# A change to a kernel

A Trainium2 kernel in raw Bass. Each change is traced through the code before it is run; then its result is given, and at the end why.

## The inputs

From the reference program:

~~~python
kernel_name = 'mk_prb_d1_jaxref_r4_2d4126'
~~~

The reference program's inputs, by name, type and shape:

~~~text
L0_attn_x: float32 [8, 512, 256]
L0_attn_W_q: float32 [256, 256]
L0_attn_b_q: float32 [256]
L0_attn_W_k: float32 [256, 256]
L0_attn_b_k: float32 [256]
L0_attn_W_v: float32 [256, 256]
L0_attn_b_v: float32 [256]
L0_attn_W_o: float32 [256, 256]
L0_attn_b_o: float32 [256]
L0_attn_rel_k_table: float32 [5, 16]
L0_attn_rel_v_table: float32 [5, 16]
L0_ffn_W_r: float32 [256, 256]
L0_ffn_W_k: float32 [256, 256]
L0_ffn_W_v: float32 [256, 256]
L0_ffn_mu_r: float32 [256]
L0_ffn_mu_k: float32 [256]
~~~

## The kernel

This version passes the check below. Parts that the changes do not touch are left out, as marked.

~~~python
from contextlib import ExitStack
import concourse.bass as bass
from concourse import mybir
F32 = mybir.dt.float32
F16 = mybir.dt.float16
ALU = mybir.AluOpType
ACT = mybir.ActivationFunctionType
P = 128
HEADS, HD = 16, 16
CH = 2
GROUP = 4
STEPS = 8
# ... lines 13 to 15 left out
M_UNIT = 64.0
MASKED = -1e30
EPS = 1e-5
ROOT_GUESS = 0x5F3759DF
NEWTON = 3
KEY_AT = [768, 0, 512, 384]
KEY_STEP = 384
HEAD_COLS = 1280
FILLS = [
    [(0, 0, 0)],
    [(0, 1, 0), (0, 3, 384)],
    [(1, 0, 0)],
    [(1, 1, 0), (1, 3, 384)],
    [(0, 2, 0), (1, 2, 256)],
]
# ... lines 31 to 39 stand in the diff
    ("k", 0, 1, 0, 1, [13, 15]),
    ("q", 1, 1, 1, 0, [16, 19]),
    ("heads", 3, -1, 1, 1, [21]),
# ... lines 43 to 58 stand in the diff
    ("ffn_v", 0, 1, 1, 0, [58, 59, 60, 61]),
    ("gate", 1, 1, 1, 1, [61, 62, 63, 63]),
]
BANK_OF = {(what, which): bank for what, which, _, _, bank, _ in JOBS}
class Batch:
    def __init__(self, offset, register=None):
        self.offset, self.register = offset, register
# ... lines 66 to 69 left out
    @property
    def parity(self):
# ... lines 72 to 77 stand in the diff
    def __init__(self, sem, n, first, unit=1):
        self.sem, self.n, self.first, self.unit = sem, n, first, unit
    def after(self, it, pos):
        fixed = (self.n * (it.offset - self.first[0]) + pos - self.first[1] + 1) * self.unit
        if it.register is None:
            return self.sem, max(fixed, 0)
        assert fixed > 0, "an event before the first, in the loop"
        return self.sem, it.register * (2 * self.n * self.unit) + fixed
    def happened(self, it, pos):
        return it.register is not None or (it.offset, pos) >= self.first
def rwkv_attention_block(nc, x, W_q, b_q, W_k, b_k, W_v, b_v, W_o, b_o, rel_k, rel_v, W_r, W_fk, W_fv,
                         mu_r, mu_k, out):
    BATCHES, SEQ, E = x.shape
    TB = SEQ // P
    NG = HEADS // GROUP
# ... lines 93 to 95 left out
    with ExitStack() as ctx:
        def sb(name, shape, dt=F32):
            return ctx.enter_context(nc.sbuf_tensor(name, shape, dt))
        def sem(name):
# ... lines 100 to 117 stand in the diff
        w_sum = [sb(f"w_sum{i}", [P, TB, E]) for i in range(2)]
        stats = sb("stats", [P, TB, 6])
# ... lines 120 to 122 left out
        xf = sb("xf", [P, CH, SEQ + 1])
        dx = sb("dx", [P, CH, SEQ])
        xr = sb("xr", [P, CH, SEQ])
        xk = dx
# ... lines 127 to 132 stand in the diff
        v_prev = [sb(f"v_prev{i}", [P, TB, E]) for i in range(2)]
        v_next = sb("v_next", [P, TB, E])
        ffn_act = sb("ffn_act", [P, CH, SEQ])
        gate = sb("gate", [P, TB, E])
# ... lines 137 to 142 stand in the diff
        m16 = [sb(f"m16_{g}", [P, GROUP, TB], F16) for g in range(NG)]
        mT = sb("mT", [HEADS, P], F16)
        band_arg = [sb(f"band_arg{g}", [P, 2, GROUP, TB]) for g in range(NG)]
# ... lines 146 to 154 left out
        y = sb("y", [P, TB, E])
        yT = sb("yT", [P, CH, SEQ])
        split_q = [nc.dram_tensor(f"split_q{c}", (2 * P, SEQ), F16, kind="Internal").ap() for c in range(CH)]
# ... lines 158 to 167 stand in the diff
        x_loaded = count("x_loaded", 1, (-2, 0), 16)
        ln_step = count("ln_step", 2, (-2, 0))
# ... lines 170 to 178 left out
        k_high = count("k_high", 2, (-1, 0))
        k_low = count("k_low", 2, (-1, 0))
# ... lines 181 to 187 stand in the diff
        v_shifted = count("v_shifted", 3, (-1, 0), 16)
        dx_made = count("dx_made", 2, (-1, 0))
# ... lines 190 to 192 left out
        ffn_k_taken = count("ffn_k_taken", 2, (-1, 0))
        gate_made = count("gate_made", 2, (-1, 0))
        gate_taken = count("gate_taken", 2, (-1, 0))
# ... lines 196 to 206 left out
        m_turned = count("m_turned", 4, (-1, 3))
        m_copied = count("m_copied", 4, (-1, 3))
# ... lines 209 to 215 stand in the diff
        band_step = count("band_step", 12, (0, 3))
        band_values = count("band_values", 4, (0, 1))
# ... lines 218 to 222 left out
        yT_stored = count("yT_stored", 2, (1, 0))
        o_made = count("o_made", 2, (1, 0))
# ... lines 225 to 231 stand in the diff
                if n < 0:
                    n, at = n + len(JOBS), at - 1
                what, _, ahead, pos, b, _ = JOBS[n]
# ... lines 235 to 249 left out
        def max_back(n):
            back = 1
            while MAX_BANK[n - back] != MAX_BANK[n]:
                back += 1
# ... lines 254 to 269 stand in the diff
                k_src = split_k[c][half * P:(half + 1) * P, :]
                sp.wait_ge(*split_stored[c].after(it, 3))
                sp.sem_inc(sp_waited, 1)
                if it.register is not None or it.offset >= 0:
                    sp.wait_ge(*scored.after(it, 10 * g + 9))
                both = "(h r) t -> r h t"
                sp.dma_start(q_stack[g][0:32, :, :], q_src.rearrange(both, r=32)).then_inc(stack_loaded[g].sem, 16)
                sp.dma_start(k_stack[g][0:32, :, :], k_src.rearrange(both, r=32)).then_inc(stack_loaded[g].sem, 16)
                sp.dma_start(k_stack[g][32:64, :, :], k_src.rearrange(both, r=32)).then_inc(stack_loaded[g].sem, 16)
# ... lines 279 to 285 stand in the diff
                        (kh, split_k, 0, k_high), (kl, split_k, 1, k_low))):
                    if n == 0 and (it.register is not None or it.offset >= 0):
                        for g in (2 * c, 2 * c + 1):
                            sp.wait_ge(*stack_loaded[g].after(it if g == 3 else it - 1, 5))
                            sp.sem_inc(sp_waited, 1)
                    sp.wait_ge(*ready.after(it, c))
                    sp.dma_start(dst[c].rearrange("(h l e) t -> h l e t", l=2, e=HD)[:, half, :, :],
                                 src[:, c, :]).then_inc(split_stored[c].sem, 16)
            def body(it):
                nxt, late = it + 1, it - 1
                if it.real(BATCHES):
                    load_stack(late, 3)
                if has_ln(it):
                    if it.register is not None or it.offset > -2:
                        sp.wait_ge(*ln_step.after(late, 0))
                        sp.sem_inc(sp_waited, 1)
                    if it.register is not None or it.offset >= 0:
                        sp.wait_ge(*residual_copied.after(late, 1))
                    ahead = it + 2
# ... lines 305 to 310 stand in the diff
                    store_split(it, 1)
                    load_stack(it, 1)
                if late.real(BATCHES):
                    for j in range(2):
                        sp.wait_ge(*summed.after(it, j))
                        at = late.index()
                        dst = (out_rows[bass.ds(at, 1)].rearrange("o p t e -> p (o t) e")
                               if it.register is not None else out_rows[at])
                        sp.dma_start(dst[:, 2 * j:2 * j + 2, :], w_sum[late.parity][:, 2 * j:2 * j + 2, :]).then_inc(out_stored[j].sem, 16)
                if nxt.real(BATCHES):
# ... lines 321 to 324 left out
                    sp.dma_start(prev[1:113, :, :], v_next[0:112, :, :]).then_inc(v_shifted.sem, 16)
                    sp.dma_start(prev[113:128, :, :], v_next[112:127, :, :]).then_inc(v_shifted.sem, 16)
                    sp.dma_start(prev[0:1, 1:TB, :], v_next[127:128, 0:TB - 1, :]).then_inc(v_shifted.sem, 16)
                    load_stack(it, 2)
            iterations(sp, body)
            for j in range(2):
# ... lines 331 to 344 stand in the diff
            pool.wait_ge(consts_ready, 3)
# ... lines 346 to 357 stand in the diff
            nc.gpsimd.memset(band_prod[:, 1, :, 0:1], 0.0).then_inc(consts_ready, 1)
# ... lines 359 to 364 stand in the diff
                    if s == 0 and it.real(BATCHES):
                        pool.wait_ge(*gate_taken.after(it - 1, 1))
                        pool.sem_inc(pool_waited, 1)
# ... lines 368 to 416 left out
                    if s == 7 and nxt.real(BATCHES):
                        pool.wait_ge(*gate_taken.after(it, 0))
                        pool.sem_inc(pool_waited, 1)
                        g2 = gate[:, 0:2, :]
# ... lines 421 to 435 stand in the diff
                                                pattern=[[0, 2], [1, P + 1]],
                                                channel_multiplier=-1).then_inc(probs_masked.sem, 1)
                    if s == 7 and nxt.real(BATCHES):
                        pool.wait_ge(*ffn_v_taken.after(it, 1))
                        w = w_sum[nxt.parity][:, 0:2, :]
                        nc.gpsimd.tensor_tensor(w, w, gate[:, 0:2, :], ALU.add).then_inc(ffn_added.sem, 1)
# ... lines 442 to 455 stand in the diff
                nc.scalar.activation(gate[:, 2 * j:2 * j + 2, :],
                                     spare[BANK_OF["gate", j]][:, :].rearrange("p (t n) -> p t n", t=2),
                                     ACT.Tanh, scale=0.5).then_inc(gate_taken.sem, 1)
            def body(it):
                nxt, late = it + 1, it - 1
                for s in range(STEPS):
                    for k in range(SLOTS):
                        n = SLOTS * s + k
                        if k == 0 and s in TAIL and (it + TAIL[s][0]).real(BATCHES):
                            at, g = it + TAIL[s][0], TAIL[s][1]
# ... lines 466 to 479 stand in the diff
                            act.wait_ge(*split_stored[c].after(late, 3))
                            nc.scalar.activation(qf[:, c, :], src[:, :], ACT.Identity, bias=cols[:, 0, c:c + 1])
                            nc.scalar.activation(qh[:, c, :], src[:, :], ACT.Identity,
                                                 bias=cols[:, 0, c:c + 1]).then_inc(q_taken.sem, 1)
                        if n in (16, 25) and nxt.real(BATCHES):
                            c = n // 25
                            act.wait_ge(*k_made.after(it, c))
                            act.wait_ge(*split_stored[c].after(late, 3))
# ... lines 488 to 515 stand in the diff
                        if n in (48, 54) and nxt.real(BATCHES):
                            c = (n - 48) // 6
                            act.wait_ge(*ffn_k_made.after(it, c))
                            act.wait_ge(*ffn_k_taken.after(late, c))
# ... lines 520 to 537 left out
                        if k in FILL_SLOT and it.real(BATCHES):
# ... lines 539 to 543 left out
                            if f == 4:
                                dst = probs[g % 2][:, i0:i0 + 2, KEY_AT[2]:KEY_AT[2] + 256]
                                src = fill_bank[b][:, :].rearrange("p (h w) -> p h w", h=2)
                            else:
                                h, j, _ = parts[0]
                                dst = probs[g % 2][:, i0 + h, KEY_AT[j]:KEY_AT[j] + 512]
                                src = fill_bank[b][:, :]
                            nc.scalar.activation(dst, src, ACT.Exp, scale=SCALE).then_inc(probs_made.sem, 1)
                if nxt.real(BATCHES):
                    take_gate(it, 1)
# ... lines 554 to 565 stand in the diff
                nc.vector.tensor_tensor(rows[0:1, 1 + n, :].rearrange(per_head, d=HD),
                                        b_k_row[:, :].rearrange(per_head, d=HD),
                                        rel_row[:, r, :].unsqueeze(1).to_broadcast([1, HEADS, HD]), ALU.add)
            nc.vector.tensor_scalar(rows[0:1, 4:6, :], mu_rows[:, :, :], -1.0, 1.0, ALU.mult,
                                    ALU.add).then_inc(rows_ready, 1)
            for r in range(3):
                nc.vector.tensor_tensor(v_bias[:, r, :].rearrange(per_head, d=HD),
# ... lines 573 to 581 stand in the diff
                dve.wait_ge(*heads_turned.after(at, g + 2))
# ... lines 583 to 638 left out
            def shift_band(it, s):
# ... lines 640 to 643 left out
                for n in range(2):
                    last = nc.vector.scalar_tensor_tensor(band_arg[g][:, n], m16[g][:, :, :], M_UNIT,
                                                          pair[:, :, n, :].rearrange("p t h -> p h t"),
                                                          ALU.mult, ALU.add)
                last.then_inc(band_shifted.sem, 1)
            def body(it):
                nxt, late = it + 1, it - 1
# ... lines 651 to 656 stand in the diff
                            (settle_max, shift_band)[k](it, s)
                        if n in (9, 62) and (it + n // 62).real(BATCHES):
                            at, j, pos = (it, 1, 0) if n == 9 else (nxt, 0, 1)
# ... lines 660 to 664 left out
                        if n in (17, 18, 19, 26, 27, 28) and nxt.real(BATCHES):
                            c, part = (n - 17) // 9, (n - 17) % 9
                            src = spare[BANK_OF["k", c]]
                            if part == 0:
                                dve.wait_ge(*k_high.after(it, c))
                                dve.wait_ge(*q_taken.after(it, c))
                                dve.wait_ge(*split_stored[c].after(late, 3))
# ... lines 672 to 678 stand in the diff
                                nc.vector.scalar_tensor_tensor(band_prod[:, 1, c, 1:SEQ], src[:, 0:SEQ - 1],
                                                               cols[:, 3, c:c + 1], qf[:, c, 1:SEQ],
                                                               ALU.add, ALU.mult).then_inc(k_taken.sem, 1)
                        if n in (11, 12, 13, 14) and nxt.real(BATCHES):
                            c = (n - 11) % 2
                            dst, row = (xr, 4) if n < 13 else (xk, 5)
# ... lines 685 to 690 left out
                        if n in (30, 31, 32, 46, 47, 48) and nxt.real(BATCHES):
                            j, r = (n - 30) // 16, (n - 30) % 16
                            src = spare[BANK_OF["v", j]][:, :].rearrange("p (t h d) -> p t h d", t=2, h=HEADS)
# ... lines 694 to 699 left out
                            dst = (v0[nxt.parity][:, ts, :, 0:HD],
                                   v_next[:, ts, :].rearrange("p t (h d) -> p t h d", d=HD),
                                   v_own[nxt.parity][:, ts, :].rearrange("p t (h d) -> p t h d", d=HD))[r]
                            bias = v_bias[:, r, :].rearrange("p (h d) -> p h d", d=HD).unsqueeze(1)
# ... lines 704 to 711 stand in the diff
                            nc.vector.tensor_tensor(w, w,
                                                    spare[BANK_OF["o", j]][:, :].rearrange("p (t n) -> p t n", t=2),
                                                    ALU.add).then_inc(summed.sem, 1)
# ... lines 715 to 717 left out
                            nc.vector.scalar_tensor_tensor(ffn_act[:, c, :], spare[BANK_OF["ffn_k", c]][:, :], 0.0,
                                                           ffn_act[:, c, :], ALU.max, ALU.mult).then_inc(ffn_k_taken.sem, 1)
                        if n in (33, 34, 36, 37) and has_ln(it):
# ... lines 721 to 723 left out
                            last = nc.vector.bn_stats(stats[:, t, :], x_nat[it.parity][:, t, :])
# ... lines 725 to 738 left out
                        if at.real(BATCHES):
                            g, i, qb = pair // 2, 2 * (pair % 2) + k // 4, TB - 1 - k % 4
                            width = P * (qb + 1)
                            dve.wait_ge(*max_scored.after(it, 8 * s + k))
                            dve.sem_inc(dve_waited, 1)
# ... lines 744 to 747 left out
            ln_aggr = count("ln_aggr", 1, (-2, 0))
# ... lines 749 to 771 stand in the diff
                token_blocks = dict(v=(w_v, xf, 1, v_made), o=(w_o, yT, 0, o_made), gate=(w_rT, xr, 0, gate_made),
                                    ffn_v=(w_fvT, ffn_act, 0, ffn_v_made))
# ... lines 774 to 804 left out
                elif what == "heads":
                    pe.wait_ge(*o_taken.after(of, which + 2))
                    for t in range(TB):
                        last = nc.tensor.transpose(dst[:, P * t:P * (t + 1)], oT[:, P * t:P * (t + 1)], ident[:, :])
# ... lines 809 to 814 left out
                elif what == "xf":
                    pe.wait_ge(*xn_made.after(late, 0))
                    for t in range(TB):
                        last = nc.tensor.transpose(dst[:, P * t:P * (t + 1)], xn[:, t, P * which:P * (which + 1)], ident[:, :])
                    last.then_inc(xn_turned.sem, 1)
                elif what == "yT":
                    pe.wait_ge(*y_made.after(late, 5))
# ... lines 822 to 839 stand in the diff
                            if pair % 2 == 0 and k == 0:
                                pe.wait_ge(*stack_loaded[g].after(at if g == 3 else at - 1, 5))
# ... lines 842 to 845 left out
                        if k in FILL_SLOT and it.real(BATCHES):
# ... lines 847 to 851 left out
                            for h, j, col in parts:
                                last = nc.tensor.matmul(fill_bank[b][:, col:col + SEQ - P * j],
                                                        k_stack[g][:, i0 + h, P * j:P * (j + 1)],
                                                        q_stack[g][:, i0 + h, P * j:SEQ], start=True, stop=True)
                            last.then_inc(scored.sem, 1)
                        at = it if s >= 2 else it - 1
                        if k in (2, 5) and at.real(BATCHES):
                            g = (s - 2) // 2 % NG
                            j = 2 * (s % 2) + (k - 2) // 3
                            if j == 0:
                                pe.wait_ge(*probs_masked.after(at, 2 * g + 1))
                                pe.wait_ge(*o_taken.after(at, g + 1))
                                if g == 0:
                                    pe.wait_ge(*v_stored.after(at - 1, 1))
                            for i in range(GROUP):
                                last = nc.tensor.matmul(o_bank[32 * i:32 * (i + 1), P * j:SEQ],
# ... lines 868 to 897 left out
~~~

## The check

Each version is built for the chip and then run in the instruction-level simulator with its race detector on. The run must end, and the outputs must be finite and agree with the reference within bounds. A version can fail by a data race, a semaphore race, a deadlock, NaN or inf, wrong values, a read of memory that it has not written, or a refusal by the build. The simulator fills memory that was never written with NaN and refuses most reads of bytes that still belong to an earlier tile.

## Change 1, to the kernel above

~~~diff
--- before.py
+++ after.py
@@ -31,9 +31,9 @@
 FILL_SLOT = {0: 0, 1: 1, 3: 2, 4: 3, 6: 4}
 MAX_BANK = [n % 3 for n in range(STEPS * SLOTS - 1)] + [1]
 JOBS = [
-    ("heads", 2, -1, 0, 0, [1]),
-    ("xf", 0, 1, 0, 1, [3]),
-    ("xf", 1, 1, 1, 0, [4]),
+    ("xf", 0, 1, 0, 1, [0]),
+    ("xf", 1, 1, 1, 1, [3]),
+    ("heads", 2, -1, 0, 0, [4]),
     ("ffn_v", 1, 0, 0, 1, [5, 6, 7, 8]),
     ("q", 0, 1, 0, 0, [9, 11]),
     ("m", 1, 0, 0, 1, [11]),
@@ -43,16 +43,17 @@
     ("k", 1, 1, 1, 0, [22, 24]),
     ("m", 2, 0, 1, 1, [25]),
     ("v", 0, 1, 0, 1, [27, 28, 29, 29]),
-    ("band", 0, 1, 0, 0, [29]),
-    ("yT", 0, -1, 0, 0, [31]),
+    ("pairs", 0, 1, 0, 0, [29]),
+    ("band", 0, 1, 0, 0, [31]),
+    ("yT", 0, -1, 0, 1, [33]),
     ("yT", 1, -1, 1, 0, [33]),
-    ("heads", 0, 0, 2, 1, [33]),
-    ("o", 0, -1, 0, 0, [35, 36, 37, 38]),
-    ("o", 1, -1, 1, 1, [39, 40, 41, 42]),
+    ("heads", 0, 0, 2, 1, [35]),
+    ("o", 0, -1, 0, 0, [36, 37, 38, 39]),
+    ("o", 1, -1, 1, 1, [40, 41, 42, 43]),
     ("m", 3, 0, 2, 0, [41]),
     ("v", 1, 1, 1, 0, [43, 44, 45, 45]),
     ("ffn_k", 0, 1, 0, 1, [46, 47]),
-    ("heads", 1, 0, 3, 0, [49]),
+    ("heads", 1, 0, 3, 0, [50]),
     ("ffn_k", 1, 1, 1, 1, [51, 53]),
     ("gate", 0, 1, 0, 0, [52, 54, 55, 56]),
     ("m", 0, 1, 3, 1, [58]),
@@ -72,6 +73,8 @@
         return self.offset % 2
     def real(self, batches):
         return self.register is not None or 0 <= self.offset < batches
+    def is_first(self, offset):
+        return self.register is None and self.offset == offset
     def index(self):
         return self.offset if self.register is None else self.register * 2 + self.offset
 class Count:
@@ -100,18 +103,14 @@
             return ctx.enter_context(nc.semaphore(name))
         w_q, w_k, w_v, w_o = (sb(f"w_{n}", [P, CH, E]) for n in "qkvo")
         w_rT, w_fkT, w_fvT = (sb(n, [P, CH, E]) for n in ("w_rT", "w_fkT", "w_fvT"))
-        rows = sb("rows", [1, 6, E])
         rel_row = sb("rel_row", [1, 3, HD])
-        b_k_row = sb("b_k_row", [1, E])
-        mu_rows = sb("mu_rows", [1, 2, E])
         cols = sb("cols", [P, 6, CH])
         rel_v_all = sb("rel_v_all", [P, 3, HD])
-        b_v_all = sb("b_v_all", [P, E])
         b_o_all = sb("b_o_all", [P, E])
         v_bias = sb("v_bias", [P, 3, E])
         ident = sb("ident", [P, P])
         ident16 = sb("ident16", [P, P], F16)
-        head_ones = sb("head_ones", [P, 8])
+        head_ones = sb("head_ones", [P, 32])
         one = sb("one", [1, 1])
         key_mask = sb("key_mask", [P, SEQ])
         x_nat = [sb(f"x_nat{i}", [P, TB, E]) for i in range(2)]
@@ -127,6 +126,7 @@
         qf = sb("qf", [P, CH, SEQ])
         qh, ql, kh, kl = (sb(n, [P, CH, SEQ], F16) for n in ("qh", "ql", "kh", "kl"))
         band_prod = sb("band_prod", [P, 2, CH, SEQ])
+        pair_rows = sb("pair_rows", [P, SEQ])
         band = [sb(f"band{i}", [P, TB, 2, HEADS]) for i in range(2)]
         v0 = [sb(f"v0_{i}", [P, TB, HEADS, 2 * HD]) for i in range(2)]
         v_own = [sb(f"v_own{i}", [P, TB, E]) for i in range(2)]
@@ -137,6 +137,11 @@
         q_stack = [sb(f"q_stack{g}", [P, GROUP, SEQ], F16) for g in range(NG)]
         k_stack = [sb(f"k_stack{g}", [P, GROUP, SEQ], F16) for g in range(NG)]
         probs = [sb(f"probs{i}", [P, GROUP, HEAD_COLS]) for i in range(2)]
+        staging = probs[1][:, :, :].rearrange("p h n -> p (h n)")
+        rows = staging[0:1, 0:6 * E].rearrange("p (r n) -> p r n", n=E)
+        b_k_row = staging[0:1, 6 * E:7 * E]
+        mu_rows = staging[0:1, 7 * E:9 * E].rearrange("p (r n) -> p r n", n=E)
+        b_v_all = staging[:, 9 * E:10 * E]
         spill = [sb(f"spill{i}", [P, SEQ], F16) for i in range(3)]
         mx = [sb(f"mx{g}", [P, GROUP, TB]) for g in range(NG)]
         beside = sb("beside", [P, TB, HEADS])
@@ -158,10 +163,12 @@
         split_k = [nc.dram_tensor(f"split_k{c}", (2 * P, SEQ), F16, kind="Internal").ap() for c in range(CH)]
         bank = [ctx.enter_context(nc.psum_tensor(f"bank{i}", [P, 512], F32)) for i in range(8)]
         max_bank, fill_bank, o_bank, spare = bank[0:3], bank[3:5], bank[5], bank[6:8]
-        weights_in, rows_in = sem("weights_in"), sem("rows_in")
+        weights_in = [sem(f"w_{n}_in") for n in ("q", "k", "v", "o", "ffn")]
+        rows_in = sem("rows_in")
         consts_ready, vconsts_ready, turned_weights, cols_made = (
             sem(n) for n in ("consts_ready", "vconsts_ready", "turned_weights", "cols_made"))
-        setup_taken, rows_ready = sem("setup_taken"), sem("rows_ready")
+        weights_taken, cols_taken, rows_ready, zeros_ready = (
+            sem(n) for n in ("weights_taken", "cols_taken", "rows_ready", "zeros_ready"))
         pool_waited, dve_waited, sp_waited = sem("pool_waited"), sem("dve_waited"), sem("sp_waited")
         def count(name, n, first, unit=1):
             return Count(sem(name), n, first, unit)
@@ -181,7 +188,9 @@
         k_taken = count("k_taken", 2, (-1, 0))
         split_stored = [count(f"split_stored{c}", 4, (-1, 0), 16) for c in range(CH)]
         stack_loaded = [count(f"stack_loaded{g}", 6, (0 if g == 3 else -1, 0), 16) for g in range(NG)]
-        band_summed = count("band_summed", 1, (-1, 0))
+        pairs_summed = count("pairs_summed", 1, (-1, 0))
+        pairs_taken = count("pairs_taken", 1, (-1, 0))
+        band_turned = count("band_turned", 1, (-1, 0))
         band_taken = count("band_taken", 1, (-1, 0))
         v_made = count("v_made", 2, (-1, 0))
         v_stored = count("v_stored", 2, (-1, 0))
@@ -209,7 +218,7 @@
         m_row = [count(f"m_row{g}", 1, (-1 if g == 0 else 0, 0), 16) for g in range(NG)]
         scored = count("scored", 40, (0, 0))
         probs_made = count("probs_made", 40, (0, 0))
-        diagonals_masked = count("diagonals_masked", 8, (0, 0))
+        diagonals_masked = count("diagonals_masked", 16, (0, 0))
         probs_masked = count("probs_masked", 8, (0, 0))
         o_added = count("o_added", 4, (0, 1))
         o_taken = count("o_taken", 4, (0, 2))
@@ -225,7 +234,7 @@
         summed = count("summed", 2, (1, 0))
         out_stored = [count(f"out_stored{j}", 1, (1, 0), 16) for j in range(2)]
         last_read = dict(heads=heads_taken, ffn_v=ffn_v_taken, xf=xf_stored, q=q_taken, m=m_copied, k=k_taken,
-                         band=band_taken, yT=yT_stored, v=v_stored, o=summed, ffn_k=ffn_k_taken, gate=gate_taken)
+                         pairs=pairs_taken, band=band_taken, yT=yT_stored, v=v_stored, o=summed, ffn_k=ffn_k_taken, gate=gate_taken)
         def spare_free(job, it):
             n, at, bank = job - 1, it, JOBS[job][4]
             while True:
@@ -254,16 +263,17 @@
             return back
         SETTLE = {1: (0, 1), 3: (0, 2), 5: (0, 3), 7: (1, 0)}
         TAIL = {0: (-1, 2), 2: (-1, 3), 4: (0, 0), 6: (0, 1)}
-        TAKE = (2, 22, 34, 50)
+        TAKE = (5, 22, 36, 51)
         BAND = {1: (-1, 3), 3: (0, 0), 5: (0, 1), 7: (0, 2)}
         block = ctx.enter_context(nc.Block())
         @block.sync
         def _(sp):
-            for src, dst in ((W_q, w_q), (W_k, w_k), (W_v, w_v), (W_o, w_o)):
-                sp.dma_start(dst[:, :, :], src.rearrange("(c p) n -> p c n", p=P)).then_inc(weights_in, 16)
-            for n, src in enumerate((W_r, W_fk, W_fv)):
-                sp.dma_start(probs[0][:, n, 0:CH * E].rearrange("p (c n) -> p c n", c=CH),
-                             src.rearrange("(c p) n -> p c n", p=P)).then_inc(weights_in, 16)
+            def load_weights():
+                for n, (src, dst) in enumerate(((W_q, w_q), (W_k, w_k), (W_v, w_v), (W_o, w_o))):
+                    sp.dma_start(dst[:, :, :], src.rearrange("(c p) n -> p c n", p=P)).then_inc(weights_in[n], 16)
+                for n, src in enumerate((W_r, W_fk, W_fv)):
+                    sp.dma_start(probs[0][:, n, 0:CH * E].rearrange("p (c n) -> p c n", c=CH),
+                                 src.rearrange("(c p) n -> p c n", p=P)).then_inc(weights_in[4], 16)
             def load_stack(it, g):
                 c, half = g // 2, g % 2
                 q_src = split_q[c][half * P:(half + 1) * P, :]
@@ -279,7 +289,7 @@
                 halves = q_src.rearrange("(h l e) t -> l e h t", l=2, e=HD)
                 sp.dma_start(q_stack[g][32:48, :, :], halves[1]).then_inc(stack_loaded[g].sem, 16)
                 sp.dma_start(q_stack[g][48:64, :, :], halves[0]).then_inc(stack_loaded[g].sem, 16)
-                sp.dma_start(q_stack[g][64:65, :, :], k_stack[g][65:66, :, :]).then_inc(stack_loaded[g].sem, 16)
+                sp.dma_start(q_stack[g][64:65, :, :], q_stack[g][65:66, :, :]).then_inc(stack_loaded[g].sem, 16)
             def store_split(it, c):
                 for n, (src, dst, half, ready) in enumerate((
                         (qh, split_q, 0, q_taken), (ql, split_q, 1, q_low),
@@ -305,6 +315,10 @@
                     where = ahead.offset if it.register is None else ahead.index() % BATCHES
                     sp.dma_start(x_nat[it.parity][:, :, :], x_rows[bass.ds(where, 1)].rearrange("o p t e -> p (o t) e")
                                  if it.register is not None else x_rows[where]).then_inc(x_loaded.sem, 16)
+                if it.is_first(-2):
+                    load_weights()
+                if it.is_first(-1):
+                    sp.wait_ge(zeros_ready, NG)
                 if nxt.real(BATCHES):
                     store_split(it, 0)
                     load_stack(it, 0)
@@ -331,14 +345,6 @@
                 sp.wait_ge(*out_stored[j].after(Batch(BATCHES), 0))
         @block.gpsimd
         def _(pool):
-            for part, src in ((rows[0:1, 0, :], b_q), (b_k_row[:, :], b_k), (mu_rows[0:1, 0, :], mu_r),
-                              (mu_rows[0:1, 1, :], mu_k)):
-                pool.dma_start(part, src.rearrange("(o n) -> o n", o=1)).then_inc(rows_in, 16)
-            pool.dma_start(rel_row[:, :, :], rel_k[0:3, :].rearrange("(o r) d -> o r d", o=1)).then_inc(rows_in, 16)
-            pool.dma_start(rel_v_all[:, :, :],
-                           rel_v[0:3, :].rearrange("(o r) d -> o r d", o=1).to_broadcast([P, 3, HD])).then_inc(rows_in, 16)
-            pool.dma_start(b_v_all[:, :], b_v.rearrange("(o n) -> o n", o=1).to_broadcast([P, E])).then_inc(rows_in, 16)
-            pool.dma_start(b_o_all[:, :], b_o.rearrange("(o n) -> o n", o=1).to_broadcast([P, E])).then_inc(rows_in, 16)
             nc.gpsimd.memset(ident[:, :], 0.0).then_inc(consts_ready, 1)
             nc.gpsimd.memset(head_ones[:, :], 1.0).then_inc(consts_ready, 1)
             nc.gpsimd.memset(key_mask[:, :], 0.0).then_inc(consts_ready, 1)
@@ -346,12 +352,12 @@
             nc.gpsimd.affine_select(out=ident[:, :], in_=ident[:, :], compare_op=ALU.not_equal, fill=1.0,
                                     base=0, pattern=[[-1, P]], channel_multiplier=1).then_inc(consts_ready, 1)
             nc.gpsimd.affine_select(out=head_ones[:, :], in_=head_ones[:, :], compare_op=ALU.is_ge, fill=0.0,
-                                    base=0, pattern=[[-HD, 8]], channel_multiplier=1).then_inc(consts_ready, 1)
+                                    base=0, pattern=[[-HD, 32]], channel_multiplier=1).then_inc(consts_ready, 1)
             nc.gpsimd.affine_select(out=key_mask[:, :], in_=key_mask[:, :], compare_op=ALU.is_ge, fill=MASKED,
                                     base=SEQ - P - 2, pattern=[[-1, SEQ]], channel_multiplier=1).then_inc(consts_ready, 1)
             pool.wait_ge(consts_ready, 6)
             nc.gpsimd.affine_select(out=head_ones[:, :], in_=head_ones[:, :], compare_op=ALU.is_ge, fill=0.0,
-                                    base=HD - 1, pattern=[[HD, 8]], channel_multiplier=-1).then_inc(consts_ready, 1)
+                                    base=HD - 1, pattern=[[HD, 32]], channel_multiplier=-1).then_inc(consts_ready, 1)
             nc.gpsimd.tensor_copy(ident16[:, :], ident[:, :]).then_inc(consts_ready, 1)
             nc.gpsimd.memset(one[:, :], 1.0).then_inc(consts_ready, 1)
             nc.gpsimd.memset(xf[:, :, 0:1], 0.0).then_inc(consts_ready, 1)
@@ -359,6 +365,10 @@
             for i in range(2):
                 nc.gpsimd.memset(v_prev[i][0:1, 0, :], 0.0).then_inc(consts_ready, 1)
                 nc.gpsimd.memset(v0[i][:, :, :, HD:2 * HD], 1.0).then_inc(consts_ready, 1)
+            pool.wait_ge(consts_ready, 15)
+            for g in range(NG):
+                nc.gpsimd.memset(q_stack[g][64:128, :, :].bitcast(F32), 0.0).then_inc(zeros_ready, 1)
+            pool.wait_ge(zeros_ready, NG)
             def body(it):
                 nxt = it + 1
                 for s in range(STEPS):
@@ -421,15 +431,16 @@
                         nc.gpsimd.tensor_scalar(g2, g2, 0.5, 0.5, ALU.mult, ALU.add).then_inc(gate_ready.sem, 1)
                     if it.real(BATCHES):
                         g, i0 = s // 2, 2 * (s % 2)
-                        pool.wait_ge(*probs_made.after(it, 5 * s + 4))
-                        pool.sem_inc(pool_waited, 1)
                         pr = probs[g % 2][:, i0:i0 + 2, :]
                         for h in range(2):
+                            pool.wait_ge(*probs_made.after(it, 5 * s + 2 * h + 1))
+                            pool.sem_inc(pool_waited, 1)
                             part = pr[:, h, 0:3 * KEY_STEP].rearrange("p (j w) -> p j w", w=KEY_STEP)[:, :, 0:P + 1]
-                            last = nc.gpsimd.affine_select(out=part, in_=part, compare_op=ALU.is_ge, fill=0.0, base=-2,
-                                                           pattern=[[0, 3], [1, P + 1]], channel_multiplier=-1)
-                        last.then_inc(diagonals_masked.sem, 1)
-                        pool.wait_ge(*diagonals_masked.after(it, s))
+                            nc.gpsimd.affine_select(out=part, in_=part, compare_op=ALU.is_ge, fill=0.0, base=-2,
+                                                    pattern=[[0, 3], [1, P + 1]],
+                                                    channel_multiplier=-1).then_inc(diagonals_masked.sem, 1)
+                        pool.wait_ge(*probs_made.after(it, 5 * s + 4))
+                        pool.wait_ge(*diagonals_masked.after(it, 2 * s + 1))
                         pool.sem_inc(pool_waited, 1)
                         part = pr[:, :, KEY_AT[2]:KEY_AT[2] + P + 1]
                         nc.gpsimd.affine_select(out=part, in_=part, compare_op=ALU.is_ge, fill=0.0, base=-2,
@@ -442,14 +453,24 @@
             iterations(pool, body)
         @block.scalar
         def _(act):
-            for n, dst in enumerate((w_rT, w_fkT, w_fvT)):
-                act.wait_ge(turned_weights, n + 1)
-                nc.scalar.activation(dst[:, :, :], bank[2 + n][:, :].rearrange("p (c n) -> p c n", c=CH),
-                                     ACT.Copy).then_inc(setup_taken, 1)
-            act.wait_ge(cols_made, 1)
-            nc.scalar.activation(cols[:, :, :], o_bank[:, 0:12].rearrange("p (a c) -> p a c", c=CH),
-                                 ACT.Copy).then_inc(setup_taken, 1)
-            act.wait_ge(setup_taken, 4)
+            for part, src in ((rows[0:1, 0, :], b_q), (b_k_row[:, :], b_k), (mu_rows[0:1, 0, :], mu_r),
+                              (mu_rows[0:1, 1, :], mu_k)):
+                act.dma_start(part, src.rearrange("(o n) -> o n", o=1)).then_inc(rows_in, 16)
+            act.dma_start(rel_row[:, :, :], rel_k[0:3, :].rearrange("(o r) d -> o r d", o=1)).then_inc(rows_in, 16)
+            act.dma_start(rel_v_all[:, :, :],
+                           rel_v[0:3, :].rearrange("(o r) d -> o r d", o=1).to_broadcast([P, 3, HD])).then_inc(rows_in, 16)
+            act.dma_start(b_v_all[:, :], b_v.rearrange("(o n) -> o n", o=1).to_broadcast([P, E])).then_inc(rows_in, 16)
+            act.dma_start(b_o_all[:, :], b_o.rearrange("(o n) -> o n", o=1).to_broadcast([P, E])).then_inc(rows_in, 16)
+            def take_weights():
+                for n, dst in enumerate((w_rT, w_fkT, w_fvT)):
+                    act.wait_ge(turned_weights, n + 1)
+                    nc.scalar.activation(dst[:, :, :], bank[3 + n][:, :].rearrange("p (c n) -> p c n", c=CH),
+                                         ACT.Copy).then_inc(weights_taken, 1)
+            def take_cols():
+                act.wait_ge(cols_made, 1)
+                nc.scalar.activation(cols[:, :, :], o_bank[:, 0:12].rearrange("p (a c) -> p a c", c=CH),
+                                     ACT.Copy).then_inc(cols_taken, 1)
+                act.wait_ge(cols_taken, 1)
             def take_gate(it, j):
                 act.wait_ge(*gate_made.after(it, j))
                 act.wait_ge(*ffn_added.after(it if j else it - 1, 1 - j))
@@ -466,14 +487,28 @@
                             act.wait_ge(*o_added.after(at, g + 1))
                             act.wait_ge(*heads_turned.after(at, g + 1))
                             nc.scalar.activation(oT[:, :], o_bank[:, :], ACT.Copy).then_inc(o_taken.sem, 1)
-                        if n in (4, 5) and nxt.real(BATCHES):
-                            c = n - 4
+                        if n == 0 and it.is_first(-1):
+                            take_cols()
+                        if n == 27 and it.is_first(-1):
+                            take_weights()
+                        if n in (1, 4) and nxt.real(BATCHES):
+                            c = n // 4
                             act.wait_ge(*xn_turned.after(it, c))
                             act.wait_ge(*mixed.after(late, 3))
                             nc.scalar.activation(xf[:, c, 1:SEQ + 1], spare[BANK_OF["xf", c]][:, :],
                                                  ACT.Copy).then_inc(xf_stored.sem, 1)
-                        if n in (12, 21) and nxt.real(BATCHES):
-                            c = n // 21
+                        if s in SETTLE and n == {1: 12, 3: 26, 5: 42, 7: 59}[s] and (it + SETTLE[s][0]).real(BATCHES):
+                            at, g = it + SETTLE[s][0], SETTLE[s][1]
+                            act.wait_ge(*m_turned.after(at, g - 1))
+                            before = (at, g - 1) if g else (at - 1, 3)
+                            act.wait_ge(*m_row[before[1]].after(before[0] - (before[1] == 0), 0))
+                            nc.scalar.activation(mT[:, :], spare[BANK_OF["m", g]][0:HEADS, 0:P // 2].bitcast(F16),
+                                                 ACT.Copy).then_inc(m_copied.sem, 1)
+                            act.wait_ge(*m_copied.after(at, g - 1))
+                            act.dma_start(q_stack[g][64:65, :, :].rearrange("p h (t q) -> p (h t) q", q=P),
+                                          mT[:, :]).then_inc(m_row[g].sem, 16)
+                        if n in (12, 20) and nxt.real(BATCHES):
+                            c = n // 20
                             src = spare[BANK_OF["q", c]]
                             act.wait_ge(*q_made.after(it, c))
                             act.wait_ge(*k_taken.after(late, c))
@@ -488,28 +523,24 @@
                             nc.scalar.activation(kh[:, c, :], spare[BANK_OF["k", c]][:, :], ACT.Identity,
                                                  bias=cols[:, 1, c:c + 1]).then_inc(k_high.sem, 1)
                         if n == 30 and nxt.real(BATCHES):
-                            act.wait_ge(*band_summed.after(it, 0))
-                            nc.scalar.activation(band[nxt.parity][:, :, :, :],
-                                                 spare[BANK_OF["band", 0]][:, 0:P].rearrange("p (t a h) -> p t a h", a=2, h=HEADS),
+                            act.wait_ge(*pairs_summed.after(it, 0))
+                            act.wait_ge(*band_turned.after(late, 0))
+                            nc.scalar.activation(pair_rows[:, :], spare[BANK_OF["pairs", 0]][:, :],
+                                                 ACT.Copy).then_inc(pairs_taken.sem, 1)
+                        if n == 32 and nxt.real(BATCHES):
+                            act.wait_ge(*band_turned.after(it, 0))
+                            nc.scalar.activation(band[nxt.parity][:, :, :, :].rearrange("p t a (c h) -> p (t a c) h", h=8),
+                                                 spare[BANK_OF["band", 0]][:, :].rearrange("p (g w) -> p g w", w=32)[:, :, 0:8],
                                                  ACT.Copy).then_inc(band_taken.sem, 1)
                         if s in SETTLE and (it + SETTLE[s][0]).real(BATCHES):
                             at, g = it + SETTLE[s][0], SETTLE[s][1]
-                            if k == 2:
+                            if k == 3:
                                 act.wait_ge(*band_shifted.after(at, g - 1))
                                 act.wait_ge(*band_values.after(at - 1, g + 1))
                                 nc.scalar.activation(band_exp[g][:, :, :, :], band_arg[g][:, :, :, :], ACT.Exp,
                                                      scale=SCALE).then_inc(band_exped.sem, 1)
-                            if n == {1: 12, 3: 26, 5: 42, 7: 59}[s]:
-                                act.wait_ge(*m_turned.after(at, g - 1))
-                                before = (at, g - 1) if g else (at - 1, 3)
-                                act.wait_ge(*m_row[before[1]].after(before[0] - (before[1] == 0), 0))
-                                nc.scalar.activation(mT[:, :], spare[BANK_OF["m", g]][0:HEADS, 0:P // 2].bitcast(F16),
-                                                     ACT.Copy).then_inc(m_copied.sem, 1)
-                                act.wait_ge(*m_copied.after(at, g - 1))
-                                act.dma_start(q_stack[g][64:65, :, :].rearrange("p h (t q) -> p (h t) q", q=P),
-                                              mT[:, :]).then_inc(m_row[g].sem, 16)
-                        if n in (32, 34) and late.real(BATCHES):
-                            c = (n - 32) // 2
+                        if n in (34, 35) and late.real(BATCHES):
+                            c = n - 34
                             act.wait_ge(*y_turned.after(it, c))
                             nc.scalar.activation(yT[:, c, :], spare[BANK_OF["yT", c]][:, :],
                                                  ACT.Copy).then_inc(yT_stored.sem, 1)
@@ -554,12 +585,6 @@
             iterations(act, body)
         @block.vector
         def _(dve):
-            for g in range(NG):
-                nc.vector.memset(q_stack[g][64:128, :, :], 0.0)
-                nc.vector.memset(k_stack[g][64:128, :, :], 0.0).then_inc(vconsts_ready, 1)
-            dve.wait_ge(vconsts_ready, NG)
-            for g in range(NG):
-                nc.vector.memset(k_stack[g][64:65, :, :], M_UNIT).then_inc(vconsts_ready, 1)
             dve.wait_ge(rows_in, 8 * 16)
             per_head = "p (h d) -> p h d"
             for n, r in enumerate((0, 2, 1)):
@@ -573,9 +598,12 @@
                                         b_v_all[:, :].rearrange(per_head, d=HD),
                                         rel_v_all[:, r, :].unsqueeze(1).to_broadcast([P, HEADS, HD]),
                                         ALU.add).then_inc(vconsts_ready, 1)
-            dve.wait_ge(vconsts_ready, 2 * NG + 3)
-            dve.wait_ge(consts_ready, 15)
-            dve.wait_ge(setup_taken, 4)
+            def finish_setup():
+                for g in range(NG):
+                    nc.vector.memset(k_stack[g][64:128, :, :], M_UNIT).then_inc(vconsts_ready, 1)
+                dve.wait_ge(vconsts_ready, NG + 3)
+                dve.wait_ge(consts_ready, 15)
+                dve.wait_ge(cols_taken, 1)
             def take_heads(it, s):
                 at, g = it + TAIL[s][0], TAIL[s][1]
                 src = spare[BANK_OF["heads", g]][:, :].rearrange("p (t h d) -> p t h d", t=TB, h=GROUP)
@@ -651,6 +679,8 @@
                 for s in range(STEPS):
                     for k in range(SLOTS):
                         n = SLOTS * s + k
+                        if n == 0 and it.is_first(-1):
+                            finish_setup()
                         if n in TAKE and (it + TAIL[s][0]).real(BATCHES):
                             take_heads(it, s)
                         if s in SETTLE and k < 2 and (it + SETTLE[s][0]).real(BATCHES):
@@ -672,7 +702,7 @@
                                 nc.vector.scalar_tensor_tensor(kl[:, c, :], src[:, :], cols[:, 1, c:c + 1], kh[:, c, :],
                                                                ALU.add, ALU.subtract).then_inc(k_low.sem, 1)
                             elif part == 1:
-                                dve.wait_ge(*band_summed.after(late, 0))
+                                dve.wait_ge(*pairs_summed.after(late, 0))
                                 nc.vector.scalar_tensor_tensor(band_prod[:, 0, c, :], src[:, :], cols[:, 2, c:c + 1],
                                                                qf[:, c, :], ALU.add, ALU.mult)
                             else:
@@ -704,8 +734,8 @@
                             last = nc.vector.tensor_tensor(dst, src, bias.to_broadcast([P, 2, HEADS, HD]), ALU.add)
                             if r == 2:
                                 last.then_inc(v_stored.sem, 1)
-                        if n in (39, 43) and late.real(BATCHES):
-                            j = (n - 39) // 4
+                        if n in (40, 44) and late.real(BATCHES):
+                            j = (n - 40) // 4
                             dve.wait_ge(*o_made.after(it, j))
                             dve.wait_ge(*ffn_added.after(late, 0))
                             w = w_sum[late.parity][:, 2 * j:2 * j + 2, :]
@@ -749,23 +779,37 @@
             iterations(dve, body)
         @block.tensor
         def _(pe):
-            pe.wait_ge(weights_in, 7 * 16)
+            pe.wait_ge(rows_ready, 1)
             pe.wait_ge(consts_ready, 15)
-            for n in range(3):
-                for ci in range(CH):
-                    for di in range(CH):
-                        at = E * di + P * ci
-                        last = nc.tensor.transpose(bank[2 + n][:, E * ci + P * di:E * ci + P * (di + 1)],
-                                                   probs[0][:, n, at:at + P], ident[:, :])
-                last.then_inc(turned_weights, 1)
-            pe.wait_ge(rows_ready, 1)
             for r in range(6):
                 for c in range(CH):
                     last = nc.tensor.matmul(o_bank[:, CH * r + c:CH * r + c + 1], rows[0:1, r, P * c:P * (c + 1)],
                                             one[:, :], start=True, stop=True)
             last.then_inc(cols_made, 1)
-            pe.wait_ge(setup_taken, 4)
-            pe.wait_ge(vconsts_ready, 2 * NG)
+            def turn_weights():
+                pe.wait_ge(weights_in[4], 3 * 16)
+                pe.wait_ge(cols_taken, 1)
+                for n in range(3):
+                    for ci in range(CH):
+                        for di in range(CH):
+                            at = E * di + P * ci
+                            last = nc.tensor.transpose(bank[3 + n][:, E * ci + P * di:E * ci + P * (di + 1)],
+                                                       probs[0][:, n, at:at + P], ident[:, :])
+                    last.then_inc(turned_weights, 1)
+            def wait_for_setup(n):
+                if n == 9:
+                    pe.wait_ge(weights_in[0], 16)
+                if n == 13:
+                    pe.wait_ge(weights_in[1], 16)
+                if n == 26:
+                    turn_weights()
+                    pe.wait_ge(weights_in[2], 16)
+                    pe.wait_ge(weights_in[3], 16)
+                if n == 40:
+                    pe.wait_ge(zeros_ready, NG)
+                    pe.wait_ge(vconsts_ready, NG + 3)
+                if n == 46:
+                    pe.wait_ge(weights_taken, 3)
             def spare_work(it, job, n):
                 what, which, ahead, pos, b, parts = JOBS[job]
                 of, late, dst = it + ahead, it - 1, spare[b]
@@ -822,18 +866,24 @@
                     for t in range(TB):
                         last = nc.tensor.transpose(dst[:, P * t:P * (t + 1)], y[:, t, P * which:P * (which + 1)], ident[:, :])
                     last.then_inc(y_turned.sem, 1)
+                elif what == "pairs":
+                    pe.wait_ge(*k_taken.after(it, 1))
+                    for a in range(2):
+                        for c in range(CH):
+                            at = 32 * (2 * a + c)
+                            last = nc.tensor.matmul(dst[at:at + 32, :], head_ones[:, :], band_prod[:, a, c, :],
+                                                    start=True, stop=True, skip_group_check=True)
+                    last.then_inc(pairs_summed.sem, 1)
                 elif what == "band":
-                    pe.wait_ge(*k_taken.after(it, 1))
+                    pe.wait_ge(*pairs_taken.after(it, 0))
                     for t in range(TB):
-                        for a in range(2):
-                            for c in range(CH):
-                                at = 2 * HEADS * t + HEADS * a + 8 * c
-                                last = nc.tensor.matmul(dst[:, at:at + 8], band_prod[:, a, c, P * t:P * (t + 1)],
-                                                        head_ones[:, :], start=True, stop=True)
-                    last.then_inc(band_summed.sem, 1)
+                        last = nc.tensor.transpose(dst[:, P * t:P * (t + 1)], pair_rows[:, P * t:P * (t + 1)], ident[:, :])
+                    last.then_inc(band_turned.sem, 1)
             def body(it):
                 for s in range(STEPS):
                     for k in range(SLOTS):
+                        if it.is_first(-1):
+                            wait_for_setup(8 * s + k)
                         at, pair = max_target(it, s)
                         if at.real(BATCHES):
                             g, i, qb = pair // 2, 2 * (pair % 2) + k // 4, TB - 1 - k % 4
~~~

### Trace

1. Hunks in order.
- JOBS: `xf` moves to slots 0 and 3 on spare bank 1, heads 2 to slot 4; `pairs` is new, and `band`, `yT`, `heads`, `o` move.
- `is_first` is added.
- `rows`, `b_k_row`, `mu_rows`, `b_v_all` become views of `probs[1]`; `head_ones` grows to 32 columns; `pair_rows` is added.
- Setup semaphores are split; `band_summed` becomes `pairs_summed`, `pairs_taken`, `band_turned`; `diagonals_masked` goes from 8 to 16.
- `TAKE` changes. SP loads weights at offset -2 and waits `zeros_ready` at -1; the `q_stack` row 64 reset now comes from `q_stack` row 65.
- Pool zeroes the `q_stack` upper rows, and its diagonal masking waits per head.
- ACT gets the row DMAs, deferred `take_cols`/`take_weights`, and moved q, xf, m, band and yT copies.
- DVE gets `finish_setup`. PE gets `turn_weights`, `wait_for_setup` and the pairs/band jobs.

2. Staging views. E = 256, so 10*E = 2560 of the 5120 columns of `probs[1]`. Could ACT overwrite them too early? Its exps into `probs[1]` come at offset 0. PE reads `rows` before `cols_made`, for which ACT waits. DVE reads `b_v_all` before the three `v_bias` increments, and PE waits `vconsts_ready, NG + 3` (4 + 3 = 7) at slot 40 of offset -1, before any `scored` event. The views are safe.

3. Deferred weights. The transposes go to banks 3, 4 and 5. Bank 5 holds the cols result, and PE waits `cols_taken` first. ACT's `take_weights` at 27 follows PE's slot 26. PE waits `weights_taken, 3` at slot 46, where ffn_k first uses `w_fkT`. `w_q` is awaited at 9, `w_k` at 13, `w_v` and `w_o` at 26, against first uses at 9, 13 and 27. `probs[0]` is rewritten by ACT only after ACT itself met `turned_weights` 3. No cycle appears: `turn_weights` needs only SP's loads and `cols_taken` from ACT slot 0.

4. Stack rows. `k_stack[64:128]` is now 64.0 throughout, while q rows 65 to 127 are zero, so only row 64 contributes, as before. SP waits `zeros_ready, NG` before its first reset copy. The four Pool memsets give exactly 4.

5. Pairs. `head_ones` column j is one for 16j <= p <= 16j+15, and zero for j >= 8. Four matmuls write [32, 512] at partitions 0, 32, 64 and 96, each a legal column tile covering its own quadrant, so the four starts do not clear each other. After the transpose, column 128t + 32(2a+c) + h holds the sum; ACT's `(g w)` view with g = 4t + 2a + c matches `(t a c) h`. `pair_rows` is protected by `band_turned.after(late, 0)`, and `band_prod` by `pairs_summed.after(late, 0)`. The numbers agree.

6. Spare banks. Bank 0: pairs 29, ACT 30, band 31, ACT 32, yT1 33, ACT 35, o0 36-39, DVE 40, m3 41, ACT 42, v1 43. Bank 1: v0 27-29, DVE 30-32, yT0 33, ACT 34, heads0 35, DVE 36, o1 40-43, DVE 44, ffn_k0 46. Each reader precedes the next job's slot. At the start, xf0 at 0, ACT 1, xf1 at 3, ACT 4. `TAKE` slots 5, 22, 36, 51 give s = 0, 2, 4, 6, the keys of `TAIL`. `n // 4` and `n // 20` give 0 and 1. The body of `spare_free` is partly left out; nothing printed forms a cycle.

7. Pool masking. Old code: one wait `probs_made.after(it, 5 * s + 4)`, then both heads. New code: `probs_made.after(it, 5 * s + 2 * h + 1)` per head. Fills f = 0..4 are: (h0,j0); (h0,j1 and j3); (h1,j0); (h1,j1 and j3); (j2 of both heads). With `KEY_AT = [768, 0, 512, 384]`, f=0 writes 768..1279 of head 0, f=1 writes 0..511, and f=4 writes 512..767 of both heads. Question: does the per-head select stay inside f=0 and f=1 for head 0?

8. `part` steps by `KEY_STEP` = 384 and takes `[:, :, 0:P + 1]`, 129 columns: 0..128, 384..512 and 768..896. The middle run ends at column 512, inclusive. That column belongs to f=4, whose destination is `KEY_AT[2]:KEY_AT[2] + 256`. The select is in place (`out=part, in_=part`), so it reads and writes column 512.

9. Values at it=0, s=0: Pool's h=0 waits for event 1 (f=0, f=1), its h=1 for event 3 (f=2, f=3). ACT produces event 4 at slot 6, writing columns 512..767 of both heads. The wait for 5s+4 now stands after both selects. Does ACT wait for Pool in the other direction? Lines 539 to 543 are left out, but a wait there for this step's `diagonals_masked` would have deadlocked the old code, where Pool waited for f=4 before masking. An order through PE would need `probs_masked` of this same step, also produced after f=4. So neither side orders Pool's access to column 512 against ACT's write.

10. A middle trip, s=3: Pool waits 16 for h=0 and 18 for h=1, and f=4 is 19; same gap. At s=7 it is 36, 38 and 39. Every step of every batch has the overlap, for both heads. The final values would usually survive, since the block 2 select fills column 512 (w=0, w-p-2 < 0) with zero after both waits. That rescues the number and not the ordering. On the first use of `probs[0]` column 512 may also be unwritten when Pool reads it, because the staged weights cover only columns 0..511; this is a second face of the same access.

11. Weighing. Setup and pairs close on printed waits; for the bank moves nothing printed forms a cycle. The one-column overlap between Pool's early select and ACT's f=4 exp is unordered in every step. The forecast is a data race on `probs` column 512, at the first masked step of batch 0; an unwritten read at that column is the nearest alternative.

Verdict before the run: it fails with a data race (chance of passing: 7 in 100).

### Result

The version failed with a data race.

~~~text
RaceCondition: Single-core race (core 0)
WRITE(probs0) without proper synchronization with prior op WRITE(probs0) which is Pool instruction #36, but this WRITE is only synchronized with Pool instructions through #31.
Prior Instruction I-504 :  PL TensorScalarAffineSelect out=[dt.float32@probs0_set:[[5120, 128], [384, 3], [1, 129]]] in=[R[Pool_zero], dt.float32@probs0_set:[[5120, 128], [384, 3], [1, 129]]] base=-2 pattern=[[0, 3], [1, 129]] channel_multiplier=-1 compare_op=AluOpType.is_ge fill_value=nan  update:S[diagonals_masked]++1
Current Instruction I-1363 : ACT Activation wait:S[scored]>=5 out=[dt.float32@probs0_set+512:[[5120, 128], [1280, 2], [1, 256]]] in=[dt.float32@bank3_set:[[512, 128], [1, 512]], 0, 0.25, 0] func=ActivationFunctionType.Exp  update:S[probs_made]++1
~~~

## Trying a fix

Steps 8 and 9 found it: I-504, Pool's select with runs `[384, 3], [1, 129]`, reaches column 512, which I-1363, ACT's f=4 exp at `probs0_set+512`, writes unordered. The early select must stop the block 3 run at column 511; block 2's later select already zeroes column 512.

~~~diff
--- before.py
+++ after.py
@@ -436,8 +436,10 @@
                             pool.wait_ge(*probs_made.after(it, 5 * s + 2 * h + 1))
                             pool.sem_inc(pool_waited, 1)
-                            part = pr[:, h, 0:3 * KEY_STEP].rearrange("p (j w) -> p j w", w=KEY_STEP)[:, :, 0:P + 1]
-                            nc.gpsimd.affine_select(out=part, in_=part, compare_op=ALU.is_ge, fill=0.0, base=-2,
-                                                    pattern=[[0, 3], [1, P + 1]],
-                                                    channel_multiplier=-1).then_inc(diagonals_masked.sem, 1)
+                            for kb in (0, 1, 3):
+                                width = min(P + 1, SEQ - P * kb)
+                                part = pr[:, h, KEY_AT[kb]:KEY_AT[kb] + width]
+                                last = nc.gpsimd.affine_select(out=part, in_=part, compare_op=ALU.is_ge, fill=0.0, base=-2,
+                                                               pattern=[[1, width]], channel_multiplier=-1)
+                            last.then_inc(diagonals_masked.sem, 1)
                         pool.wait_ge(*probs_made.after(it, 5 * s + 4))
                         pool.wait_ge(*diagonals_masked.after(it, 2 * s + 1))
~~~

The early selects now cover columns 768 to 896, 0 to 128 and 384 to 511, all written by the fills already awaited, so f=4 shares no byte with them. One increment per head keeps 16 per batch. Two selects per head carry no increment, as the first head's select did in the passing kernel. The main risk is a second fault later in the batch, in the moved bank jobs or left-out waits, that this race hid. Chance of passing: 77 in 100.

The patched version passed the check.

The run shows that the race on column 512 is gone and that the check finds no second fault behind it; it was not run on a chip. The patch cures the fault: the early selects and f=4 share no byte. The early masking per head stays, and no wait is added; one Pool select per head becomes three. The other hunks passed together with it, so none is proven alone.

## Why change 1 failed

Accesses by two engines to the same bytes, at least one of them a write, need an order between them; the missing order comes from the message, and the one-column overlap comes from the code. Before the change, the wait for `5 * s + 4` stood before the selects of both heads and protected column 512.

On a chip the printed code points to no harm from this pair: the later block 2 select runs after f=4 and the early selects, and fills column 512 with 0 on every partition, since 0 - p - 2 is negative. Not run.

The trace in hindsight. Steps 8 and 9 decided it: the inclusive end at column 512, and the missing order against f=4. The positions recounted there and in step 10 hold: 1, 3, 4 at s=0; 16, 18, 19 at s=3; 36, 38, 39 at s=7.

Step 9 rested on lines 539 to 543, left out, and argued that no wait there could help; the message settles that. Step 6 left `spare_free` partly unseen; the patched version passed with the job table untouched, which supports it. The possible unwritten read of column 512 in step 10 was not reported. The patched version lacks it, since its early selects stay off that column and the block 2 select waits for f=4.

To carry over. When one late wait is split into earlier waits per head or block, list the exact inclusive columns of each strided access, the last one included. Check that each write by another engine to one of those columns is ordered against the access: before it where the access needs the value, otherwise before or after it.
